# Attention phase: moving the initial fill of the running-max table from the Pool engine to the Vector engine

A Trainium2 kernel in raw Bass, reviewed for correctness before it was run.

## The reference

~~~python
import numpy as np
import jax
import jax.numpy as jnp
def _softmax(x, axis=-1):
    return jax.nn.softmax(x, axis=axis)
def _gelu(x):
    return jax.nn.gelu(x, approximate=True)
def _silu(x):
    return jax.nn.silu(x)
def _sigmoid(x):
    return jax.nn.sigmoid(x)
def _layernorm(x, axis=-1, eps=1e-05):
    m = jnp.mean(x, axis=axis, keepdims=True)
    v = jnp.var(x, axis=axis, keepdims=True)
    return (x - m) / jnp.sqrt(v + eps)
def _scatter_add(tgt, idx, src, axis=0):
    return tgt.at[idx].add(src)
def _segment_sum(src, seg, n):
    return jax.ops.segment_sum(src, seg, n)
kernel_name = 'mk_seq_preln_d1_jaxref_r4_7a21b0'
def setup_inputs(seed: int=0):
    np.random.seed(seed)
    _w = jnp.asarray
    def _L0_attn_setup():
        import jax, jax.numpy as jnp
        import numpy as np
        N_EMBD = 256
        N_HEAD = 16
        HEAD = N_EMBD // N_HEAD
        key = jax.random.key(seed)
        ks = jax.random.split(key, 6)
        B, S = (4, 512)
        scale = 1.0 / np.sqrt(N_EMBD)
        return {'x': jax.random.normal(ks[0], (B, S, N_EMBD), dtype=jnp.float32), 'Wq': jax.random.normal(ks[1], (N_EMBD, N_EMBD), dtype=jnp.float32) * scale, 'Wk': jax.random.normal(ks[2], (N_EMBD, N_EMBD), dtype=jnp.float32) * scale, 'Wv': jax.random.normal(ks[3], (N_EMBD, N_EMBD), dtype=jnp.float32) * scale, 'Wo': jax.random.normal(ks[4], (N_EMBD, N_EMBD), dtype=jnp.float32) * scale, 'bo': jnp.zeros((N_EMBD,), dtype=jnp.float32)}
    _L0_attn_in = _L0_attn_setup()
    def _L0_ffn_setup():
        import jax, jax.numpy as jnp
        import numpy as np
        INT8_MAX = 127.0
        def _absmax_scale(x, axes):
            amax = jnp.max(jnp.abs(x), axis=axes, keepdims=True)
            return jnp.maximum(amax, 1e-12) / INT8_MAX
        key = jax.random.key(seed)
        k1, k2 = jax.random.split(key)
        lhs = jax.random.normal(k1, (4, 2048, 256), dtype=jnp.float32)
        rhs = jax.random.normal(k2, (256, 256), dtype=jnp.float32)
        return {'lhs': lhs, 'rhs': rhs}
    _L0_ffn_in = _L0_ffn_setup()
    _d = {'L0_attn_x': _L0_attn_in['x'], 'L0_attn_Wq': _L0_attn_in['Wq'], 'L0_attn_Wk': _L0_attn_in['Wk'], 'L0_attn_Wv': _L0_attn_in['Wv'], 'L0_attn_Wo': _L0_attn_in['Wo'], 'L0_attn_bo': _L0_attn_in['bo'], 'L0_ffn_rhs': _L0_ffn_in['rhs']}
    _x0 = _d['L0_attn_x']
    _d['L0_attn_x'] = jax.random.normal(jax.random.fold_in(jax.random.key(seed), 1), (4, 2048, 256), dtype=_x0.dtype)
    del _x0
    return _d
def reference(L0_attn_x, L0_attn_Wq, L0_attn_Wk, L0_attn_Wv, L0_attn_Wo, L0_attn_bo, L0_ffn_rhs):
    def _L0_attn_ref(x, Wq, Wk, Wv, Wo, bo):
        import jax, jax.numpy as jnp
        import numpy as np
        N_EMBD = 256
        N_HEAD = 16
        HEAD = N_EMBD // N_HEAD
        B, S, _ = x.shape
        def split_heads(t):
            return t.reshape(B, S, N_HEAD, HEAD).transpose(0, 2, 1, 3)
        q = split_heads(x @ Wq)
        k = split_heads(x @ Wk)
        v = split_heads(x @ Wv)
        scores = jnp.einsum('bhqd,bhkd->bhqk', q, k) * HEAD ** (-0.5)
        causal = jnp.tril(jnp.ones((S, S), dtype=bool))
        scores = jnp.where(causal, scores, -jnp.inf)
        weights = jax.nn.softmax(scores, axis=-1)
        out = jnp.einsum('bhqk,bhkd->bhqd', weights, v)
        out = out.transpose(0, 2, 1, 3).reshape(B, S, N_EMBD)
        return out @ Wo + bo
    def _L0_ffn_ref(lhs, rhs):
        import jax, jax.numpy as jnp
        import numpy as np
        INT8_MAX = 127.0
        def _absmax_scale(x, axes):
            amax = jnp.max(jnp.abs(x), axis=axes, keepdims=True)
            return jnp.maximum(amax, 1e-12) / INT8_MAX
        lhs_scale = _absmax_scale(lhs, (2,))
        rhs_scale = _absmax_scale(rhs, (0,))
        q_lhs = jnp.clip(jnp.round(lhs / lhs_scale), -INT8_MAX, INT8_MAX).astype(jnp.int8)
        q_rhs = jnp.clip(jnp.round(rhs / rhs_scale), -INT8_MAX, INT8_MAX).astype(jnp.int8)
        acc = jax.lax.dot_general(q_lhs, q_rhs, (((2,), (0,)), ((), ())), preferred_element_type=jnp.int32)
        return acc.astype(jnp.float32) * lhs_scale * rhs_scale
    x = L0_attn_x
    x = x + _L0_attn_ref(_layernorm(x, axis=-1), L0_attn_Wq, L0_attn_Wk, L0_attn_Wv, L0_attn_Wo, L0_attn_bo)
    x = x + _L0_ffn_ref(_layernorm(x, axis=-1), L0_ffn_rhs)
    return x
_drawn_inputs = setup_inputs
def setup_inputs(seed=0):
    import zlib
    import numpy as np
    out = dict(_drawn_inputs(seed))
    spreads = {'L0_attn_bo': (0.0, 0.1)}
    factors = {}
    for name, (base, spread) in spreads.items():
        noise = np.random.default_rng([zlib.crc32(name.encode()), seed]).standard_normal(out[name].shape)
        drawn = base * np.exp(spread * noise) if base else spread * noise
        out[name] = jnp.asarray(drawn.astype(out[name].dtype))
    for name, factor in factors.items():
        out[name] = (out[name] * factor).astype(out[name].dtype)
    return out
~~~

## The kernel before

This version failed with a data race:

~~~text
RaceCondition: Serialization hazard (Pool instruction with Q7 core 0 writing SBUF partitions 96-111 then Pool instruction with Q7 core 6 writing SBUF partitions 96-111): the earlier instruction is Pool instruction #14 and engine Pool is only synchronized with Pool instructions through #12 when the current instruction issues; two Q7 cores both reading, or both writing, the same 16 SBUF partitions at the same time can corrupt data and hang the Pool engine (seen on trn2 hardware). Make the Pool engine wait for the earlier instruction's completion before it issues the current one.
Earlier instruction:
I-7404 :  PL Memset out=[dt.bfloat16@K1_set+786432:[[8192, 3], [1, 8192]]] mode=Const constant=16256  update:S[init]++1
Current instruction:
I-7405 :  PL Memset out=[dt.float32@pmax_set:[[256, 128], [1, 256]]] mode=Const constant=4284592614  update:S[init]++1
~~~

Parts that the change does not touch are left out, as marked.

~~~python
import concourse.bass as bass
from concourse import mybir
from contextlib import ExitStack
F32 = mybir.dt.float32
BF16 = mybir.dt.bfloat16
ALU = mybir.AluOpType
ACT = mybir.ActivationFunctionType
AX = mybir.AxisListType
B, S, D = 4, 2048, 256
H, DH = 16, 16
P = 128
TOK = B * S
CH = 512
NCH = S // CH
TPC = CH // P
KC = D // P
G = 4
NG = H // G
ITS = B * NG
NT = S // P
PARTS = 3
TERMS = [(0, 0), (0, 1), (1, 0), (1, 1), (0, 2), (2, 0)]
ROWS = DH * len(TERMS)
STACK = ROWS + PARTS
NEG = -3.0e38
EPS = 1e-5
MAGIC = 12582912.0
SCALE = float(DH) ** -0.5
def chunk_pairs():
    return [(a, k) for k in reversed(range(NCH)) for a in reversed(range(k, NCH))]
MAX_ITEMS = [(h, a * TPC + t, k) for a, k in chunk_pairs() for t in range(TPC) for h in range(G)]
STEPS = [(c, kb) for c in reversed(range(NCH)) for kb in range(TPC * (c + 1))]
NMAX = len(MAX_ITEMS) + 2
NSTEP = len(STEPS)
LAG = 2
PRING = 4
# ... lines 37 to 45 left out
def build(nc, x, Wq, Wk, Wv, Wo, bo, Wf, out):
    x_t = x.rearrange("b s d -> (b s) d")
    out_t = out.rearrange("b s d -> (b s) d")
    def dram(name, shape, dt):
        return nc.dram_tensor(name, shape, dt, kind="Internal").ap()
# ... lines 51 to 55 left out
    with ExitStack() as ctx:
        passed = {e: ctx.enter_context(nc.semaphore(f"passed_{e}")) for e in ("sp", "pool", "dve")}
        PS = ctx.enter_context(nc.psum_tensor("psum", [P, 8, 512], F32))
        identf = ctx.enter_context(nc.sbuf_tensor("identf", [P, P], F32))
        identb = ctx.enter_context(nc.sbuf_tensor("identb", [P, P], BF16))
        mask = ctx.enter_context(nc.sbuf_tensor("mask", [P, CH], F32))
        eps = ctx.enter_context(nc.sbuf_tensor("eps", [P, 1], F32))
# ... lines 63 to 67 left out
def constants(nc, passed, identf, identb, mask, eps):
    with ExitStack() as ctx:
        set_ = ctx.enter_context(nc.semaphore("c_set"))
        done = ctx.enter_context(nc.semaphore("c_done"))
        block = ctx.enter_context(nc.Block())
        @block.gpsimd
        def _(pool):
            nc.gpsimd.memset(identf[:], 0.0).then_inc(set_, 1)
            nc.gpsimd.memset(identb[:], 0.0).then_inc(set_, 1)
            nc.gpsimd.memset(mask[:], 0.0).then_inc(set_, 1)
            nc.gpsimd.memset(eps[:], EPS).then_inc(done, 1)
            hold(pool, set_, 3, passed["pool"])
            for m in (identf, identb):
                nc.gpsimd.affine_select(out=m[:], in_=m[:], compare_op=ALU.not_equal, fill=1.0, base=0,
                                        pattern=[[-1, P]], channel_multiplier=1).then_inc(done, 1)
            nc.gpsimd.affine_select(out=mask[:, CH - P:], in_=mask[:, CH - P:], compare_op=ALU.is_ge, fill=NEG,
                                    base=0, pattern=[[-1, P]], channel_multiplier=1).then_inc(done, 1)
            hold(pool, done, 4, passed["pool"])
def project(nc, passed, x_t, Wq, Wk, Wv, qk_d, v_d, PS, identf, eps):
    ctx = ExitStack()
    with ctx:
        def sb(name, shape, dt=F32):
            return ctx.enter_context(nc.sbuf_tensor(name, shape, dt))
        def sem(name):
            return ctx.enter_context(nc.semaphore(name))
# ... lines 93 to 121 left out
        STORES = 2 * PARTS + NG
# ... lines 123 to 264 left out
                            m = nc.tensor.matmul(PS[:, 6 + t // 2, (t % 2) * D:(t % 2 + 1) * D],
                                                 xnT[s][:, k, t * P:(t + 1) * P], w[2][:, k, :],
                                                 start=k == 0, stop=k == KC - 1)
                    m.then_inc(v_ready, 1)
            over_batches(pe, batch)
def attend(nc, passed, qk_d, v_d, m_d, u_d, PS, identb, mask):
    ctx = ExitStack()
    with ctx:
        def sb(name, shape, dt=F32):
            return ctx.enter_context(nc.sbuf_tensor(name, shape, dt))
        def sem(name):
            return ctx.enter_context(nc.semaphore(name))
        Q = [sb(f"Q{p}", [STACK, G, S], BF16) for p in range(2)]
        K = [sb(f"K{p}", [STACK, G, S], BF16) for p in range(2)]
        V = [sb(f"V{p}", [P, NT, G * 32]) for p in range(2)]
        prob = [sb(f"prob{s}", [P, G, CH]) for s in range(PRING)]
        ust = [sb(f"ust{s}", [P, CH]) for s in range(2)]
        junk = [sb(f"junk{s}", [P, CH], BF16) for s in range(2)]
        pmax = sb("pmax", [P, G, NT, NCH])
        negm = sb("negm", [P, 2, 2 * NT])
        negr = sb("negr", [P, 2, 2 * NT])
        mparts = sb("mparts", [P, 2, PARTS, 2 * NT], BF16)
        mT = sb("mT", [PARTS * 2 * NT, 2, P], BF16)
        chunk_in = [[sem(f"chunk_in{p}{c}") for c in range(NCH)] for p in range(2)]
        init = sem("init")
        mrows_in = sem("mrows_in")
        m_stored = sem("m_stored")
        s_ready = sem("s_ready")
        exp_done = sem("exp_done")
        masked = sem("masked")
        p_free = sem("p_free")
        u_ready = sem("u_ready")
        u_staged = sem("u_staged")
        u_stored = [sem(f"u_stored{s}") for s in range(2)]
        mx_ready = sem("mx_ready")
        mx_free = sem("mx_free")
        comb = sem("comb")
        mp_ready = sem("mp_ready")
        mT_ready = sem("mT_ready")
        LOADS = 2 * len(TERMS) + 1
        COMB = 4
        block = ctx.enter_context(nc.Block())
        SB, UB, MB = 0, 4, 6
        def iterations(eng, body):
            with eng.Fori(0, ITS // 2 - 1) as j:
                body(j, 0)
                body(j, 1)
            body(ITS // 2 - 1, 0)
            body(ITS // 2 - 1, 1)
        def is_last(j, p, k=1):
            return isinstance(j, int) and 2 * j + p + k >= ITS
        def after(j, p):
            return (j, 1) if p == 0 else (j + 1, 0)
        @block.sync
        def _(sp):
            def load(j, p, c):
                it = j * 2 + p
                cols = slice(c * CH, (c + 1) * CH)
                for st, i in ((Q[p], 0), (K[p], 1)):
                    for t, term in enumerate(TERMS):
                        sp.dma_start(st[t * DH:(t + 1) * DH, :, cols],
                                     qk_d[i][term[i], bass.ds(it * (G * DH), G * DH), cols]
                                     .rearrange("(h d) t -> d h t", d=DH)).then_inc(chunk_in[p][c], 16)
                sp.dma_start(V[p][:, c * TPC:(c + 1) * TPC, :],
                             v_d[bass.ds(it, 1), :, c * TPC:(c + 1) * TPC, :]
                             .rearrange("o p k d -> (o p) k d")).then_inc(chunk_in[p][c], 16)
            def max_rows(j, p):
                it = j * 2 + p
                hold(sp, mT_ready, it + 1, passed["sp"])
                sp.dma_start(m_d[bass.ds(it, 1)].rearrange("o a p q n -> (p q) (o a) n"),
                             mT[:]).then_inc(m_stored, 16)
                hold(sp, m_stored, it * 16 + 32, passed["sp"])
                sp.dma_start(Q[p][ROWS:STACK, :, :].rearrange("p (a h) (q n) -> p a (h q) n", a=2, n=P),
                             m_d[bass.ds(it, 1)].rearrange("o a p q n -> p (o a) q n")
                             ).then_inc(mrows_in, 16)
            sp.sem_inc(m_stored, 16)
            for s in range(2):
                sp.sem_inc(u_stored[s], 16)
            for p in range(2):
                for c in reversed(range(NCH)):
                    load(0, p, c)
            max_rows(0, 0)
            def body(j, p):
                it = j * 2 + p
                for ci, c in enumerate(reversed(range(NCH))):
                    hold(sp, u_staged, it * NCH + ci + 3, passed["sp"])
                    sp.dma_start(u_d[bass.ds(it * G, G), :, c * CH:(c + 1) * CH].rearrange("h r t -> (h r) t"),
                                 ust[ci % 2][:]).then_inc(u_stored[ci % 2], 16)
                    if not is_last(j, p, 2):
                        load(j + 1, p, c)
                    if ci == 1 and not is_last(j, p):
                        max_rows(*after(j, p))
            iterations(sp, body)
            for s in range(2):
                hold(sp, u_stored[s], 16 + ITS * NCH // 2 * 16, passed["sp"])
        @block.tensor
        def _(pe):
            def max_tile(j, p, k):
                it = j * 2 + p
                pe.wait_ge(mx_free, it * NMAX + k + 1)
                bank = PS[:, MB + k % 2, :]
                if k >= len(MAX_ITEMS):
                    a = k - len(MAX_ITEMS)
                    if a == 0:
                        pe.wait_ge(mp_ready, it + 1)
                    nc.tensor.transpose(bank.bitcast(BF16)[0:PARTS * 2 * NT, 0:P],
                                        mparts[:, a].rearrange("p x q -> p (x q)"), identb[:]
                                        ).then_inc(mx_ready, 1)
                    return
                h, qt, kc = MAX_ITEMS[k]
                if k % (G * TPC) == 0:
                    for c in {qt // TPC, kc}:
                        pe.wait_ge(chunk_in[p][c], (j + 1) * (16 * LOADS))
                n = CH if kc < qt // TPC else (qt % TPC + 1) * P
                nc.tensor.matmul(bank[:, 0:n], Q[p][0:ROWS, h, qt * P:(qt + 1) * P],
                                 K[p][0:ROWS, h, kc * CH:kc * CH + n], start=True, stop=True
                                 ).then_inc(mx_ready, 1)
            def values(j, p, k):
                it = j * 2 + p
                c, kb = STEPS[k]
                lo = step_cols(c, kb)
                ci = NCH - 1 - c
                if kb == 0:
                    pe.wait_ge(u_staged, it * NCH + ci + 1)
                pe.wait_ge(exp_done, it * (2 * NSTEP) + 2 * k + 4)
                if kb >= TPC * c:
                    pe.wait_ge(masked, it * NT + ci * TPC + kb - TPC * c + 1)
                last = kb == TPC * (c + 1) - 1
                for h in range(G):
                    m = nc.tensor.matmul(PS[32 * h:32 * h + 32, UB + ci % 2, lo:CH], V[p][:, kb, 32 * h:32 * h + 32],
                                         prob[k % PRING][:, h, 0:CH - lo], start=kb == 0, stop=last,
                                         skip_group_check=True)
                m.then_inc(p_free, 1)
            spread = 35
            total = sum(CH - step_cols(*s) for s in STEPS[:spread])
            upto, acc = [], 0
            for s in STEPS:
                acc += CH - step_cols(*s)
                upto.append(min(len(MAX_ITEMS), round(len(MAX_ITEMS) * acc / total)))
            def body(j, p):
                it = j * 2 + p
                nj, np_ = after(j, p)
                more = not is_last(j, p)
                pe.wait_ge(mrows_in, it * 16 + 16)
                if is_last(j, p):
                    for c in range(NCH):
                        pe.wait_ge(chunk_in[p][c], (j + 1) * (16 * LOADS))
                done = 0
                for k, (c, kb) in enumerate(STEPS):
                    todo = list(range(done, upto[k])) if more else []
                    done = upto[k]
                    if more and k == NSTEP - 1:
                        todo += range(len(MAX_ITEMS), NMAX)
                    lo = step_cols(c, kb)
                    for a in range(2):
                        pe.wait_ge(exp_done, it * (2 * NSTEP) + 2 * k + a + 1)
                        for h in (2 * a, 2 * a + 1):
                            m = nc.tensor.matmul(PS[:, SB + h, 0:CH - lo], K[p][:, h, kb * P:(kb + 1) * P],
                                                 Q[p][:, h, c * CH + lo:(c + 1) * CH], start=True, stop=True)
                        m.then_inc(s_ready, 1)
                        if todo:
                            max_tile(nj, np_, todo.pop(0))
                    if k >= LAG:
                        values(j, p, k - LAG)
                    for i in todo:
                        max_tile(nj, np_, i)
                for k in range(NSTEP - LAG, NSTEP):
                    values(j, p, k)
            pe.sem_inc(p_free, PRING)
            pe.wait_ge(init, 3)
            for k in range(NMAX):
                max_tile(0, 0, k)
            iterations(pe, body)
        @block.scalar
        def _(act):
            act.sem_inc(exp_done, 2)
            act.sem_inc(u_staged, 2)
            def body(j, p):
                it = j * 2 + p
                def take(ci):
                    act.wait_ge(p_free, it * NSTEP + PRING + ends[ci] + 1)
                    act.wait_ge(u_stored[ci % 2], it * 32 + ci // 2 * 16 + 16)
                    nc.scalar.copy(ust[ci % 2][:], PS[:, UB + ci % 2, :]).then_inc(u_staged, 1)
                ends = [k for k, (c, kb) in enumerate(STEPS) if kb == TPC * (c + 1) - 1]
                for k, (c, kb) in enumerate(STEPS):
                    n = CH - step_cols(c, kb)
                    act.wait_ge(p_free, it * NSTEP + k + 1)
                    for a in range(2):
                        act.wait_ge(s_ready, it * (2 * NSTEP) + 2 * k + a + 1)
                        nc.scalar.activation(prob[k % PRING][:, 2 * a:2 * a + 2, 0:n],
                                             PS[:, SB + 2 * a:SB + 2 * a + 2, 0:n], ACT.Exp,
                                             scale=SCALE).then_inc(exp_done, 1)
                    if k - LAG - 1 in ends:
                        take(ends.index(k - LAG - 1))
                take(NCH - 1)
            iterations(act, body)
        @block.gpsimd
        def _(pool):
            for p in range(2):
                nc.gpsimd.memset(K[p][ROWS:STACK, :, :], 1.0).then_inc(init, 1)
            nc.gpsimd.memset(pmax[:], NEG).then_inc(init, 1)
            def body(j, p):
                it = j * 2 + p
                for k, (c, kb) in enumerate(STEPS):
                    if kb < TPC * c:
                        continue
                    hold(pool, exp_done, it * (2 * NSTEP) + 2 * k + 4, passed["pool"])
                    d = prob[k % PRING][:, :, 0:P]
                    nc.gpsimd.affine_select(out=d, in_=d, compare_op=ALU.is_ge, fill=0.0, base=0,
                                            pattern=[[0, G], [1, P]], channel_multiplier=-1).then_inc(masked, 1)
            iterations(pool, body)
        @block.vector
        def _(dve):
            def maxima(j, p):
                it = j * 2 + p
                n_diag = 0
                for k, (h, qt, kc) in enumerate(MAX_ITEMS):
                    if kc < qt // TPC:
                        dve.wait_ge(mx_ready, it * NMAX + k + 1)
                    else:
                        hold(dve, mx_ready, it * NMAX + k + 1, passed["dve"])
                    bank = PS[:, MB + k % 2, :]
                    o = pmax[:, h, qt, kc:kc + 1]
                    if kc < qt // TPC:
                        nc.vector.tensor_reduce(o, bank, axis=AX.X, op=ALU.max).then_inc(mx_free, 1)
                    else:
                        n = (qt % TPC + 1) * P
                        nc.vector.tensor_tensor_reduce(out=junk[n_diag % 2][:, 0:n], in0=bank[:, 0:n],
                                                       in1=mask[:, CH - n:CH], scale=1.0, scalar=NEG, op0=ALU.add,
                                                       op1=ALU.max, accum_out=o).then_inc(mx_free, 1)
                        n_diag += 1
                dve.wait_ge(mx_free, it * NMAX + len(MAX_ITEMS) + 2)
                neg = negm[:].rearrange("p a q -> p (a q)")
                nc.vector.tensor_reduce(neg, pmax[:].rearrange("p h q c -> p (h q) c"), axis=AX.X, op=ALU.max,
                                        negate=True).then_inc(comb, 1)
                dve.wait_ge(comb, it * COMB + 1)
                nc.vector.tensor_copy(mparts[:, :, 0, :], negm[:]).then_inc(comb, 1)
                dve.wait_ge(comb, it * COMB + 2)
                nc.vector.tensor_tensor(negr[:], negm[:], mparts[:, :, 0, :], ALU.subtract).then_inc(comb, 1)
                dve.wait_ge(comb, it * COMB + 3)
                nc.vector.tensor_copy(mparts[:, :, 1, :], negr[:]).then_inc(comb, 1)
                dve.wait_ge(comb, it * COMB + 4)
                nc.vector.tensor_tensor(mparts[:, :, 2, :], negr[:], mparts[:, :, 1, :],
                                        ALU.subtract).then_inc(mp_ready, 1)
                dve.wait_ge(m_stored, it * 16 + 16)
                for a in range(2):
                    k = len(MAX_ITEMS) + a
                    dve.wait_ge(mx_ready, it * NMAX + k + 1)
                    i = nc.vector.tensor_copy(mT[:, a, :],
                                              PS[:, MB + k % 2, :].bitcast(BF16)[0:PARTS * 2 * NT, 0:P])
                    i.then_inc(mx_free, 1)
                dve.wait_ge(mx_free, it * NMAX + NMAX + 2)
                dve.sem_inc(mT_ready, 1)
            dve.sem_inc(mx_free, 2)
            dve.wait_ge(init, 3)
            maxima(0, 0)
            def body(j, p):
                if not is_last(j, p):
                    maxima(*after(j, p))
            iterations(dve, body)
def invert_sums(nc, passed, u_d, r_d):
    n = ITS * G * S // P
    with ExitStack() as ctx:
        sums = ctx.enter_context(nc.sbuf_tensor("sums", [P, n], F32))
        inv = ctx.enter_context(nc.sbuf_tensor("inv", [P, n], F32))
        sums_in = ctx.enter_context(nc.semaphore("sums_in"))
        inv_ready = ctx.enter_context(nc.semaphore("inv_ready"))
        inv_out = ctx.enter_context(nc.semaphore("inv_out"))
        block = ctx.enter_context(nc.Block())
        @block.sync
        def _(sp):
            for a in range(2):
                sp.dma_start(sums[a:P:2, :], u_d[:, DH, a * n:(a + 1) * n]).then_inc(sums_in, 16)
            hold(sp, inv_ready, 1, passed["sp"])
            for a in range(2):
                sp.dma_start(r_d[:, a * n:(a + 1) * n], inv[a:P:2, :]).then_inc(inv_out, 16)
            hold(sp, inv_out, 32, passed["sp"])
        @block.vector
        def _(dve):
            dve.wait_ge(sums_in, 32)
            nc.vector.reciprocal(inv[:], sums[:]).then_inc(inv_ready, 1)
def finish(nc, passed, x_t, Wo, bo, Wf, u_d, r_d, out_t, PS, identf, identb, eps):
    ctx = ExitStack()
    with ctx:
        def sb(name, shape, dt=F32):
            return ctx.enter_context(nc.sbuf_tensor("f_" + name, shape, dt))
        def sem(name):
            return ctx.enter_context(nc.semaphore(name))
        wo = sb("wo", [P, KC, D])
        wf = sb("wf", [P, KC, D])
        wfT = sb("wfT", [P, KC, D])
        wqT = sb("wqT", [P, KC, D], BF16)
        wq = sb("wq", [P, KC, D], BF16)
        wamax = sb("wamax", [P, KC])
        wscale = sb("wscale", [P, KC])
        winv = sb("winv", [P, KC])
        wsb = sb("wsb", [P, KC, P])
        wsc = sb("wsc", [P, D])
        bob = sb("bob", [P, 1, D])
        xs = [sb(f"fx{s}", [P, TPC, D]) for s in range(2)]
        xb = [sb(f"fxb{s}", [P, TPC, D]) for s in range(2)]
        us = [sb(f"us{s}", [P, KC, CH]) for s in range(2)]
        rs = [sb(f"rs{s}", [P, KC, CH]) for s in range(2)]
        oT = [sb(f"oT{s}", [P, KC, CH]) for s in range(2)]
        x1 = [sb(f"x1{s}", [P, TPC, D]) for s in range(2)]
        hn = [sb(f"hn{s}", [P, TPC, D]) for s in range(2)]
        hq = [sb(f"hq{s}", [P, TPC, D]) for s in range(2)]
        hi = [sb(f"hi{s}", [P, TPC, D], BF16) for s in range(2)]
        hT = [sb(f"hT{s}", [P, KC, CH], BF16) for s in range(2)]
        tmp = [sb(f"tmp{s}", [P, TPC, D]) for s in range(2)]
        yo = [sb(f"yo{s}", [P, TPC, D]) for s in range(2)]
        stats = sb("fstats", [P, TPC, 6])
        mv = [sb(f"fmv{s}", [P, TPC, 2]) for s in range(2)]
        std = [sb(f"fstd{s}", [P, TPC]) for s in range(2)]
        rstd = [sb(f"frstd{s}", [P, TPC]) for s in range(2)]
        amax = [sb(f"amax{s}", [P, TPC]) for s in range(2)]
        scale = [sb(f"scale{s}", [P, TPC]) for s in range(2)]
        inv = [sb(f"finv{s}", [P, TPC]) for s in range(2)]
        f_w = sem("f_w")
        f_in = [sem(f"f_in{s}") for s in range(2)]
        wt = sem("wt")
        wpe = sem("wpe")
        xb_ready = sem("xb_ready")
        oT_ready = sem("oT_ready")
        y_ready = sem("y_ready")
        x1_ready = sem("x1_ready")
        dv = sem("dv")
        fvar = sem("fvar")
        fstd = sem("fstd_ready")
        hi_ready = sem("fhi_ready")
        hT_ps = sem("hT_ps")
        hT_ready = sem("hT_ready")
        z_ready = sem("z_ready")
        tmp_ready = sem("tmp_ready")
        out_ready = sem("out_ready")
        out_done = [sem(f"out_done{s}") for s in range(2)]
        rounded = sem("rounded")
        fstats = sem("fstats_done")
        DV = 6
        LOADS = 1 + 2 * KC
        block = ctx.enter_context(nc.Block())
        def ahead(b, c, k):
            return b + (c + k) // NCH, (c + k) % NCH
        @block.sync
        def _(sp):
            def load(b, c):
                s = c % 2
                sp.dma_start(xs[s][:], x_t[bass.ds((b * NCH + c) * CH, CH), :]
                             .rearrange("(t p) d -> p t d", p=P)).then_inc(f_in[s], 16)
                for o in range(KC):
                    heads = bass.ds(b * H + o * (P // DH), P // DH)
                    sp.dma_start(us[s][:, o, :], u_d[heads, 0:DH, c * CH:(c + 1) * CH]).then_inc(f_in[s], 16)
                    src = r_d[heads, c * CH:(c + 1) * CH].unsqueeze(1).to_broadcast([P // DH, DH, CH])
                    sp.dma_start(rs[s][:, o, :], src).then_inc(f_in[s], 16)
            sp.dma_start(wf[:], Wf.rearrange("(k p) n -> p k n", p=P)).then_inc(f_w, 16)
            sp.dma_start(wo[:], Wo.rearrange("(k p) n -> p k n", p=P)).then_inc(f_w, 16)
            sp.dma_start(bob[:], bo.rearrange("(o n) -> o n", o=1).unsqueeze(1).to_broadcast([P, 1, D])
                         ).then_inc(f_w, 16)
            for s in range(2):
                sp.sem_inc(out_done[s], 16)
            load(0, 0)
            load(0, 1)
            def batch(b, last):
                for c in range(NCH):
                    n, s = b * NCH + c, c % 2
                    if not (last and c + 2 >= NCH):
                        hold(sp, oT_ready, n + 1, passed["sp"])
                        hold(sp, xb_ready, n + 1, passed["sp"])
                        load(*ahead(b, c, 2))
                    hold(sp, out_ready, n + 3, passed["sp"])
                    sp.dma_start(out_t[bass.ds((b * NCH + c) * CH, CH), :].rearrange("(t p) d -> p t d", p=P),
                                 yo[s][:]).then_inc(out_done[s], 16)
            over_batches(sp, batch)
            for s in range(2):
                hold(sp, out_done[s], 16 + B * NCH // 2 * 16, passed["sp"])
        @block.gpsimd
        def _(pool):
            def prepare(b, c):
                n, s = b * NCH + c, c % 2
                hold(pool, f_in[s], (b * 2 + c // 2 + 1) * (16 * LOADS), passed["pool"])
                hold(pool, y_ready, n, passed["pool"])
                nc.gpsimd.tensor_tensor(oT[s][:], us[s][:], rs[s][:], ALU.mult).then_inc(oT_ready, 1)
                nc.gpsimd.tensor_tensor(xb[s][:], xs[s][:], bob[:].to_broadcast([P, TPC, D]),
                                        ALU.add).then_inc(xb_ready, 1)
            pool.sem_inc(out_ready, 2)
            hold(pool, f_w, 48, passed["pool"])
            s = 0
            hold(pool, f_in[0], 16 * LOADS, passed["pool"])
            nc.gpsimd.tensor_tensor(oT[s][:], us[s][:], rs[s][:], ALU.mult).then_inc(oT_ready, 1)
            nc.gpsimd.tensor_tensor(xb[s][:], xs[s][:], bob[:].to_broadcast([P, TPC, D]),
                                    ALU.add).then_inc(xb_ready, 1)
            def batch(b, last):
                for c in range(NCH):
                    n, s = b * NCH + c, c % 2
                    if not (last and c + 1 >= NCH):
                        prepare(*ahead(b, c, 1))
                    hold(pool, tmp_ready, n + 2, passed["pool"])
                    hold(pool, out_done[s], (b * 2 + c // 2) * 16 + 16, passed["pool"])
                    nc.gpsimd.tensor_tensor(yo[s][:], tmp[s][:], x1[s][:], ALU.add).then_inc(out_ready, 1)
            over_batches(pool, batch)
        @block.tensor
        def _(pe):
            pe.sem_inc(y_ready, 1)
            pe.wait_ge(f_w, 48)
            for o in range(KC):
                for k in range(KC):
                    i = nc.tensor.transpose(PS[:, 0, o * D + k * P:o * D + (k + 1) * P],
                                            wf[:, k, o * P:(o + 1) * P], identf[:])
            i.then_inc(wpe, 1)
            pe.wait_ge(wt, 7)
            for k in range(KC):
                for o in range(KC):
                    i = nc.tensor.transpose(PS[:, 1, :].bitcast(BF16)[:, k * D + o * P:k * D + (o + 1) * P],
                                            wqT[:, o, k * P:(k + 1) * P], identb[:])
            i.then_inc(wpe, 1)
            for o in range(KC):
                i = nc.tensor.matmul(PS[:, 2, o * P:(o + 1) * P], wsb[:, o, :], identf[:], start=True, stop=True)
            i.then_inc(wpe, 1)
            pe.wait_ge(wt, 9)
            def out_proj(b, c):
                n, s = b * NCH + c, c % 2
                pe.wait_ge(oT_ready, n + 1)
                pe.wait_ge(x1_ready, n + 1)
                for t in range(TPC):
                    for k in range(KC):
                        m = nc.tensor.matmul(PS[:, 2 * s + t // 2, (t % 2) * D:(t % 2 + 1) * D],
                                             oT[s][:, k, t * P:(t + 1) * P], wo[:, k, :],
                                             start=k == 0, stop=k == KC - 1)
                m.then_inc(y_ready, 1)
            out_proj(0, 0)
            def batch(b, last):
                for c in range(NCH):
                    n, s = b * NCH + c, c % 2
                    if not (last and c + 1 >= NCH):
                        out_proj(*ahead(b, c, 1))
                    pe.wait_ge(hi_ready, n + 1)
                    pe.wait_ge(hT_ready, n + 1)
                    for f in range(KC):
                        for t in range(TPC):
                            i = nc.tensor.transpose(
                                PS[:, 4, :].bitcast(BF16)[:, (f * TPC + t) * P:(f * TPC + t + 1) * P],
                                hi[s][:, t, f * P:(f + 1) * P], identb[:])
                    i.then_inc(hT_ps, 1)
                    pe.wait_ge(hT_ready, n + 2)
                    pe.wait_ge(tmp_ready, n + 1)
                    for t in range(TPC):
                        for k in range(KC):
                            m = nc.tensor.matmul(PS[:, 6 + t // 2, (t % 2) * D:(t % 2 + 1) * D],
                                                 hT[s][:, k, t * P:(t + 1) * P], wq[:, k, :],
                                                 start=k == 0, stop=k == KC - 1)
                    m.then_inc(z_ready, 1)
            over_batches(pe, batch)
        @block.scalar
        def _(act):
            act.sem_inc(hT_ready, 1)
# ... lines 720 to 812 left out
_INS = ['L0_attn_x', 'L0_attn_Wq', 'L0_attn_Wk', 'L0_attn_Wv', 'L0_attn_Wo', 'L0_attn_bo', 'L0_ffn_rhs']
def kernel(**inputs):
# ... lines 815 to 820 left out
    for name in _INS:
        a = _np.ascontiguousarray(inputs[name])
        arrays[f"in_{name}"] = a
        args.append(nc.dram_tensor(f"in_{name}", a.shape, _mybir.dt.from_np(a.dtype), kind="ExternalInput").ap())
    out = nc.dram_tensor("out_0", (B, S, D), F32, kind="ExternalOutput").ap()
# ... lines 826 to 829 left out
~~~

## The change

The attention phase must fill `pmax` with `NEG` before any tile maximum is stored, because blocks above the causal diagonal are never written and the final `tensor_reduce` reads every slot. The fill used to follow two Pool memsets that write rows 96 to 98 of `K[0]` and `K[1]`. It now runs on the Vector engine, which is also the only later user of `pmax`. The same `init` semaphore still collects three increments, and the Tensor and Vector engines still wait for 3.

~~~diff
--- before.py
+++ after.py
@@ -461,9 +461,8 @@
         @block.gpsimd
         def _(pool):
             for p in range(2):
                 nc.gpsimd.memset(K[p][ROWS:STACK, :, :], 1.0).then_inc(init, 1)
-            nc.gpsimd.memset(pmax[:], NEG).then_inc(init, 1)
             def body(j, p):
                 it = j * 2 + p
                 for k, (c, kb) in enumerate(STEPS):
                     if kb < TPC * c:
@@ -515,8 +514,9 @@
                     i.then_inc(mx_free, 1)
                 dve.wait_ge(mx_free, it * NMAX + NMAX + 2)
                 dve.sem_inc(mT_ready, 1)
             dve.sem_inc(mx_free, 2)
+            nc.vector.memset(pmax[:], NEG).then_inc(init, 1)
             dve.wait_ge(init, 3)
             maxima(0, 0)
             def body(j, p):
                 if not is_last(j, p):
~~~

## The check

The check is the build for the chip, then a run in the instruction-level simulator with its race detector on. The run must end, and the outputs must be finite and agree with the reference within bounds. The ways it can end:

A. it passes
B. a data race: two accesses to the same memory (SBUF, PSUM or DRAM) that nothing orders, a PSUM bank conflict among them
C. a semaphore race: a wait that different increments can meet, or an increment or clear that is not ordered with a wait and can change what the wait sees
D. deadlock or hang: instructions wait on each other for ever, whether the build finds the cycle, the simulator stops, or the run times out
E. NaN or inf turns up in an output or on the way
F. wrong values: finite, but they differ from the reference by more than the check allows
G. a read of memory that was never written or still holds another tile's data, or an access out of bounds
H. the build refuses the kernel: no space, an operand or instruction that the hardware rules do not allow, or a check of the builder such as low-precision accumulation
I. the chip stops the program with an error

## The review, before the run

**The old hazard.** The message pairs the `K1` memset, done by Q7 core 0 on partitions 96-111, with the `pmax` memset, where core 6 writes the same partitions. Nothing made Pool wait between them. With `pmax` gone from Pool, only the two `K[p][ROWS:STACK]` memsets remain. They have the same shape and start partition, so core 0 does both, and the earlier run already accepted that pair.

**The next Pool instruction.** This place deserves the least trust. The first `affine_select` on `prob` uses all 128 partitions, so core 6 again meets core 0's memset region. The Trainium skill's GPSIMD reference says that consecutive Pool instructions are not a barrier between cores, so a semaphore chain must exist.
- The first diagonal step is k = 12 (c = 3, kb = 12), and Pool holds on `exp_done` >= 28.
- ACT seeds 2 and adds two per step, so 28 needs the exps of steps 0 to 12.
- Those wait on `s_ready` from PE matmuls, which PE issues only after `pe.wait_ge(init, 3)`.
- That wait covers both Pool memsets, so the chain Pool, PE, ACT, Pool is closed.

All later Pool work, here and in `finish`, covers 128 partitions with each core on its own 16.

**`init` count.** Pool gives 2 and DVE gives 1, for a total of exactly 3. Both waits ask for 3, so no subset or order of increments can meet them early. Two engines now feed one semaphore, but nothing increments it again and neither wait sits inside a loop.

**Deadlock.** DVE issues `sem_inc(mx_free, 2)`, then the memset with no wait, and only then `dve.wait_ge(init, 3)`. Pool's memsets wait on nothing. PE's first `max_tile` needs `mx_free` >= 1, which is already there.

**`pmax` ordering.** The first maxima follow `dve.wait_ge(init, 3)`, which includes the memset's own completion. The combining reduce waits for `mx_free` >= it\*162+162, which is the seed of 2 plus all 160 items. Rewrites in the next iteration come after the `comb` waits.

**`pmax` address reuse.** If `project` used the memory of `pmax`, the DVE memset relies on the phase boundary. Pool's `K` memsets rely on that boundary and were accepted. The code at the end of `project` is not fully shown, so a little doubt stays.

**Values.** The region, the fp32 dtype and the constant `NEG` are unchanged and finite. Slots with kc above qt // TPC keep `NEG` and lose the max.

**Rest of the attention phase, which the earlier run barely entered:**
- `junk`: item k's matmul requires items up to k-2 to be done, which matches the two buffers.
- PSUM: scores use banks 0-3, values 4-5, maxima 6-7. The seeds of 2 on `exp_done`, `u_staged` and `mx_free` give exact reuse. Item 0 of the next iteration needs the bank 6 transpose copied out, and its wait says so.
- SP blocks in `max_rows` after ci = 1 until PE reaches step 39. ACT's `take(2)` and `take(3)` need only the ci = 0 and ci = 1 stores, both issued before that block, so there is no cycle.
- `load(j + 1, p, c)` overwrites chunk c after its output is staged. Chunks are processed downwards, so later queries use only lower keys.
- `mT`: 3\*2\*16 = 96 rows. DVE waits `m_stored` >= it\*16+16, which covers the previous store.
- `masked` counts 16 per iteration, and PE's index matches Pool's order.
- Value accumulation starts at kb = 0, where the output spans all 512 columns. The heads sit in separate quadrants.

**Later phases.** In `finish`, `oT`, `xb`, `us` and `rs` reuse is covered by `y_ready`, `tmp_ready`, `oT_ready` and `xb_ready`. Its ACT and DVE code is hidden, and the earlier run stopped before reaching it. Most of the remaining risk is there.

Chances: A 75%, B 9%, C 4%, D 3%, E 1%, F 4%, G 2%, H 1%, I 1%.

Forecast: A

## The result

The version passed the check.

## Why

**What the pair of runs decides.** The two versions differ only in where `pmax` is filled. With the fill on Pool, the detector stopped at "Pool instruction with Q7 core 0 writing SBUF partitions 96-111 then Pool instruction with Q7 core 6 writing SBUF partitions 96-111". With `nc.vector.memset(pmax[:], NEG).then_inc(init, 1)` on the Vector engine, the check passes. Moving the write off Pool removed the refused pair of instructions and left no other failure that the check finds.

**The Pool memsets that remain.** The loop still issues two memsets of `K[p][ROWS:STACK, :, :]` with no wait between them. The failing report named the second one as #14 and said Pool was synchronized only through #12. The memset before it, #13, was therefore also unsynchronized, yet that pair was not refused. Both write rows 96 to 98 with the same shape, so by the report's reckoning one core does both.

**The next Pool instruction on 128 partitions.** The `affine_select` on `prob` could have met the same hazard.
- Its first hold is at step 12 (c = 3, kb = 12): `exp_done` >= 28. That is the seed of 2 plus two exps for each of steps 0 to 12.
- Those exps wait for `s_ready` from PE matmuls, which come after `pe.wait_ge(init, 3)`.
- There is a second path. PE's body waits for `mrows_in`, which depends on `mT_ready`, and DVE raises that only after `dve.wait_ge(init, 3)`.

A Pool instruction on all partitions placed straight after the `K` memsets, as the old `pmax` fill was, has no such chain.

**The `init` count.** Pool gives 2 and DVE gives 1, and both waits ask for 3. All three increments are needed, so their order does not matter. DVE issues the memset before `dve.wait_ge(init, 3)`.
- If the memset stood after that line, DVE would wait for a third increment that lies behind its own wait. PE would wait for the same count, so neither could go on (not run).
- If `.then_inc(init, 1)` were left off, the count would stop at 2 with the same end (not run).

**Fill before first maximum.** The wait for 3 includes the memset's own completion, so the first `tensor_reduce` or `tensor_tensor_reduce` into `pmax` follows the fill. Lowering DVE's wait to 2 would let Pool's two increments meet it while the fill is still in flight (not run). The Trainium skill's VectorE page, "DVE Perf Modes", says that the flush between two instructions does not make a same-engine read-after-write safe; it does not speak of a write after a write, which is what the first maximum is.

**Fill before the combining reduce.** There are 160 items per iteration and `mx_free` is seeded with 2, so `it * NMAX + len(MAX_ITEMS) + 2` is it\*162 + 162, exactly all items. Slots above the causal diagonal are never written after the fill and keep `NEG`, which loses every max. The next iteration's maxima come after `dve.wait_ge(comb, it * COMB + 1)`, so the reduce has read `pmax` before it is overwritten.

**Not settled.** The body of `hold` and most of `project` are left out, as is the ACT and DVE code of `finish`. That the later phases are sound rests on the pass and not on lines that can be quoted. No run shows whether the tool's own remedy, a Pool wait before the old memset, would also have passed.

## On a chip

No chip run is shown, so behaviour and timing on silicon stay open. The tool message says that the refused kind of Pool overlap was seen on trn2 hardware to corrupt data and hang the engine. That the two remaining back-to-back `K` memsets are safe there rests on the simulator's acceptance and on the report's reckoning of which core writes them.

## The review in hindsight

The forecast was right. Two steps decided it. The first was asking what Pool does next: "This place deserves the least trust" was put on the `affine_select` over 128 partitions, and the chain was closed with the count of 28 on `exp_done`. The second was the count on `init`, with the code order on DVE: "DVE issues `sem_inc(mx_free, 2)`, then the memset with no wait, and only then `dve.wait_ge(init, 3)`."

Reading the earlier failure as evidence was also sound. The detector had reached the `pmax` memset without refusing the pair of `K` memsets, so that pair could be taken as accepted.

The chain for `affine_select` was given through PE's own `init` wait alone; the path through `mT_ready` and `mrows_in` holds as well. That omission makes the argument narrower, not wrong. The remaining doubt was placed on lines that are left out, which was fair.

## What to carry to other kernels

When an instruction is moved to another engine to clear an ordering fault, list the neighbours left on the old engine and find the wait on the earlier instruction's completion, direct or through other engines, or the explicit drain, that separates each pair touching the same partitions through different cores, where both read, both write, or one reads bytes that the other writes. On GPSIMD, program order between consecutive instructions does not supply it. Then recount the semaphore that the moved instruction feeds, and check that on its new engine it stands before any wait that needs its increment. On a new engine such as the Vector engine, a wait or an explicit drain that covers the instruction's completion is still needed before dependent work.
